# A change to a kernel

A Trainium2 kernel in raw Bass. Each change is traced through the code before it is run; then its result is given, and at the end why.

## The inputs

The reference program's inputs, by name, type and shape:

~~~text
x: float32 [8, 128, 128]
cond_8: float32 [8, 8]
L0_cond_W_base: float32 [128, 128]
L0_cond_b_base: float32 [128]
L0_cond_As: float32 [8, 16, 128]
L0_cond_Bs: float32 [8, 128, 16]
L0_ffn_router_w: float32 [8, 128]
L0_ffn_w1: float32 [8, 512, 128]
L0_ffn_b1: float32 [8, 512]
L0_ffn_w2: float32 [8, 128, 512]
L0_ffn_b2: float32 [8, 128]
L1_cond_W_up: float32 [8, 256, 128]
L1_cond_b_up: float32 [8, 256]
L1_cond_W_gate: float32 [8, 256, 128]
L1_cond_b_gate: float32 [8, 256]
L1_cond_W_down: float32 [8, 128, 256]
L1_cond_b_down: float32 [8, 128]
L1_ffn_Wg: float32 [128, 8]
L1_ffn_W1: float32 [8, 128, 512]
L1_ffn_b1: float32 [8, 512]
L1_ffn_W2: float32 [8, 512, 128]
L1_ffn_b2: float32 [8, 128]
~~~

## The kernel

This version passes the check below. Parts that the changes do not touch are left out, as marked.

~~~python
from contextlib import ExitStack
import numpy as np
import concourse.bass as bass
from concourse import mybir
P = 128
T, C = 1024, 128
NC = T // P
E = 8
R = 16
F = 512
NF = F // P
FW = F + NF
H = 256
K = 2
LORA_SCALE = 32.0 / R
RING = 4
WB_RING = 4
NB = K * T // P
NPAIR = NB + E - 1
# ... lines 20 to 26 stand in the diff
NEG = -3.0e38
F32 = mybir.dt.float32
BF16 = mybir.dt.bfloat16
I32 = mybir.dt.int32
I16 = mybir.dt.int16
U32 = mybir.dt.uint32
ALU = mybir.AluOpType
ACT = mybir.ActivationFunctionType
AX = mybir.AxisListType
_WIDTHS = [("ident", P), ("tri", P), ("iota", P), ("rev", E), ("pcol", 1), ("lt", NC * E), ("le", E),
           ("slotj", NPAIR), ("dval", K * NC), ("cval", NC), ("same", P), ("coarse", 2), ("steps", STEPS)]
# ... lines 38 to 46 left out
WU, WG, WD, BU, BG, BD = 0, H, 2 * H, 3 * H, 3 * H + 2, 3 * H + 4
CW = 3 * H + 5
def constants():
# ... lines 50 to 54 left out
    put("ident", np.eye(P))
    put("tri", p[:, None] < p[None, :])
    put("iota", p[None, :])
    put("rev", E - np.arange(E)[None, :])
    put("pcol", p[:, None])
# ... lines 60 to 67 left out
    put("dval", (P * c + T * k).reshape(1, -1))
    put("cval", P * np.arange(NC)[None, :])
    put("same", p[:, None] // NJ == p[None, :] // NJ)
    put("coarse", (p[:, None] % NJ + 1 + NJ * np.arange(2)[None, :]) * DIGITS[0])
    put("steps", (p[:, None] % NJ + 1) * np.array(DIGITS)[None, :])
    return t
def adaln_moe(nc, xT, x, first, second, rows, w1, w2, cond_w, gate_w, v1, c1, v2, consts, out):
    with ExitStack() as ctx:
        def sb(name, shape, dt=F32):
            return ctx.enter_context(nc.sbuf_tensor(name, shape, dt))
        def sem(name):
            return ctx.enter_context(nc.semaphore(name))
# ... lines 80 to 86 stand in the diff
        first_sb = sb("first_sb", [P, FIRST])
        bT_sb = first_sb[:, BO:BO + E * R]
        rt_sb = first_sb[:, RT:RT + E]
        cr_sb = first_sb[:, CR:CR + NC]
        wb_sb = first_sb[:, WB:WB + C]
        a_sb = first_sb[:, LA:LA + C]
        bb_sb = first_sb[:, BB:BB + 1]
        b_sb = sb("b_sb", [P, C])
        w1_sb = sb("w1_sb", [P, E * FW])
        w2_sb = sb("w2_sb", [P, E * NF * C])
# ... lines 97 to 99 left out
        v1_sb = sb("v1_sb", [P, E, F])
        c1_sb = sb("c1_sb", [P, E * NF])
        v2_sb = sb("v2_sb", [P, E, NF, C])
        c2b_sb = sb("c2b_sb", [P, E, C])
# ... lines 104 to 106 left out
        def const(name):
            a, b = _AT[name]
            return cst[:, a:b]
        tri = sb("tri", [P, P], BF16)
        iota = sb("iota", [P, P], BF16)
        ltle = sb("ltle", [P, NC * E + E], BF16)
        held = sb("held", [P, 1], BF16)
        ones = sb("ones", [P, P], BF16)
        same = sb("same", [P, P], BF16)
# ... lines 116 to 156 left out
        xs = sb("xs", [P, RING, C])
        w1_now = sb("w1_now", [P, WB_RING, FW])
        hT = sb("hT", [P, 2, F])
        y0 = sb("y0", [P, 3 * NC, C])
        yt = sb("yt", [P, 2, C])
        got = sb("got", [P, K, NC, C])
        xa = bsc[:].rearrange("p (c d) -> p c d", c=NC)
# ... lines 164 to 174 stand in the diff
        cexp = sb("cexp", [1, NC], I32)
        x1T = sb("x1T", [P, 2, P])
        su = sb("su", [P, 2, 2, P])
        hid = sb("hid", [P, 2, 2, P])
        dT = w_eff
        row = sb("row", [P, NC, ROW])
        sc = sb("sc", [P, NC, E])
        th = got[:, 0].rearrange("p c d -> p (c d)")
        scT = got[:, 1].rearrange("p c d -> p (c d)")
        reached = bsc[:].bitcast(BF16)[:, 0:T]
# ... lines 185 to 187 left out
        coarse_enough = sb("coarse_enough", [P, 2], BF16)
        enough = sb("enough", [P, 1], BF16)
        tau = sb("tau", [P, 1])
        thr = sb("thr", [P, 1])
        ahead = sb("ahead", [P, 1])
        gteq = sb("gteq", [P, 2, NC * E], BF16)
        pe_ = sb("pe_", [P, NC, E])
        pg_ = sb("pg_", [P, NC, E])
        past = sb("past", [P, NC, E])
        posi = sb("posi", [P, NC * E], I16)
# ... lines 198 to 200 left out
        hlf1h = sb("hlf1h", [P, NC * E, NH], BF16)
        hlfv = sb("hlfv", [P, NC, E, 2, NH], BF16)
        idx1 = sb("idx1", [P, E * NH], I32)
        xg = sb("xg", [P, E * NH, ROW])
        xsT = xg[:].rearrange("p i r -> p (i r)")[:, 0:NB * P]
        xgT = sb("xgT", [P, 2, CAP])
        h1T = sb("h1T", [P, 2, NF, CAP])
        yb = sb("yb", [P, 2, NH, C])
        Y1_RING = NC // NH
        y1 = x_sb[:].rearrange("p (r h) c -> p r h c", h=NH)
        in_first, in_xT, in_const, in_second, in_w1, in_w2, in_x, in_cw = (sem(n) for n in (
            "in_first", "in_xT", "in_const", "in_second", "in_w1", "in_w2", "in_x", "in_cw"))
        in_gw, in_v, in_crow, in_b2, in_c2b = sem("in_gw"), sem("in_v"), sem("in_crow"), sem("in_b2"), sem("in_c2b")
        dve = sem("dve_steps")
        consts_ready = sem("consts_ready")
        cexp_ready = sem("cexp_ready")
        cr2_ready, m1_ready, m1s_ready, g_ready, gmat_ready, logits = (sem(n) for n in (
            "cr2_ready", "m1_ready", "m1s_ready", "g_ready", "gmat_ready", "logits"))
        bsc_ready, w_summed, w_eff_ready, cols_ready = (sem(n) for n in (
            "bsc_ready", "w_summed", "w_eff_ready", "cols_ready"))
        hlf1h_ready, hlfv_ready = sem("hlf1h_ready"), [sem("hlfv_ready_0"), sem("hlfv_ready_1")]
        blk1h_ready, blkv_ready = sem("blk1h_ready"), [sem("blkv_ready_0"), sem("blkv_ready_1")]
        projected, c_tok_ready, rows0_written = sem("projected"), sem("c_tok_ready"), sem("rows0_written")
        mask_ready, prefix, onehots, slots = (sem(n) for n in ("mask_ready", "prefix", "onehots", "slots"))
        idx_ready, exi_ready, shift_ready, exp_ready = (sem(n) for n in (
            "idx_ready", "exi_ready", "shift_ready", "exp_ready"))
        held_in, held_ready, sidx_ready, pairm_ready, y0_cleared, yt_ready = (sem(n) for n in (
            "held_in", "held_ready", "sidx_ready", "pairm_ready", "y0_cleared", "yt_ready"))
        gathered = [sem(f"gathered_{q}") for q in range(RING)]
        x_turned, xsT_ready, w1_now_ready, h_ready, hT_ready, y_ready, y_kept, scattered, xa_ready = (
            sem(n) for n in ("x_turned", "xsT_ready", "w1_now_ready", "h_ready", "hT_ready",
                             "y_ready", "y_kept", "scattered", "xa_ready"))
        PIECES = [(0, 1), (1, 4), (4, NC)]
        got_in = [sem(f"got_in_{h}") for h in range(len(PIECES))]
        x1_ready, x1_turned, x1T_ready, upgate, silu_ready, hid_ready, down, dT_ready = (sem(n) for n in (
            "x1_ready", "x1_turned", "x1T_ready", "upgate", "silu_ready", "hid_ready", "down", "dT_ready"))
        d_turned, row_ready, logits1, tanh_ready, scT_ready, s_turned, sc_ready, rows1_written = (sem(n) for n in (
            "d_turned", "row_ready", "logits1", "tanh_ready", "scT_ready", "s_turned", "sc_ready", "rows1_written"))
        enough_ready, counted, tau_ready, tau_spread, gteq_ready, prefix1, onehot1, slots1, idx1_ready = (sem(n) for n in (
            "enough_ready", "counted", "tau_ready", "tau_spread", "gteq_ready", "prefix1", "onehot1", "slots1", "idx1_ready"))
        gathered1 = [sem(f"gathered1_{e}") for e in range(E)]
        added = [sem(f"added_{e}") for e in range(E)]
# ... lines 243 to 252 stand in the diff
            def load(dst, src, s):
                sp.dma_start(dst, src).then_inc(s, 16)
            load(first_sb[:], first, in_first)
            load(xT_sb[:], xT, in_xT)
            load(cst[:], consts, in_const)
            load(b_sb[:], second, in_second)
            load(crow_sb[:], rows[:, CNR:CNR + NC * E], in_crow)
            load(w1_sb[:], w1, in_w1)
            W2H = 6 * NF * C
            load(w2_sb[:, 0:W2H], w2[:, 0:W2H], in_w2)
# ... lines 263 to 266 left out
            load(w2_sb[:, W2H:], w2[:, W2H:], in_w2)
            load(b2_sb[:], rows[:, B2R:B2R + E * C].to_broadcast([P, E * C]), in_b2)
# ... lines 269 to 274 left out
            for e in range(E):
# ... lines 276 to 278 left out
                load(v1_sb[:, e], v1[:, e * F:(e + 1) * F], in_v)
                load(v2_sb[:, e].rearrange("p f c -> p (f c)"), v2[:, e * NF * C:(e + 1) * NF * C], in_v)
            load(x_sb[:], x.rearrange("(c p) d -> p c d", p=P), in_x)
            load(c2b_sb[:].rearrange("p e c -> p (e c)"), rows[:, C2R:C2R + E * C].to_broadcast([P, E * C]), in_c2b)
            sp.wait_ge(scattered, NB * 16)
            for h, (c0, c1_) in enumerate(PIECES):
# ... lines 285 to 296 stand in the diff
                sp.wait_ge(out_ready, g + 1)
                load(out.rearrange("(c p) d -> p c d", p=P)[:, 4 * g:4 * g + 4], x1[:, 4 * g:4 * g + 4], out_done)
            sp.wait_ge(out_done, 32)
        @block.gpsimd
        def _(pool):
            pool.wait_ge(idx_ready, 1)
# ... lines 303 to 310 left out
            def scatter(b):
                pool.wait_ge(y_kept, min(b + E, NPAIR))
                pool.indirect_dma_start(out=picked, out_offset=rows_at(sidx, b), in_=y0[:, b],
# ... lines 314 to 316 left out
                gather(b)
                if b == LAG:
                    pool.wait_ge(sidx_ready, 1)
                if b >= LAG:
                    scatter(b - LAG)
            for b in range(NB - LAG, NB):
# ... lines 323 to 330 stand in the diff
                    i = e * NH + h
                    pool.indirect_dma_start(out=xg[:, i], out_offset=None, in_=rows1,
                                            in_offset=rows_at(idx1, i)).then_inc(gathered1[e], 16)
            def add(e):
                for h in range(NH):
                    pool.wait_ge(y1_kept, NH * e + h + 1)
                    i = e * NH + h
                    pool.indirect_dma_start(out=plane[e], out_offset=rows_at(idx1, i), in_=y1[:, e % Y1_RING, h],
                                            in_offset=None).then_inc(added[e], 16)
            pool.wait_ge(hlf1h_ready, 1)
            pool.tensor_tensor(hlfv[:, :, :, 1], hlf1h[:].rearrange("p (c e) h -> p c e h", e=E),
                               const("cval").unsqueeze(2).unsqueeze(3).to_broadcast([P, NC, E, NH]), ALU.mult).then_inc(hlfv_ready[1], 1)
# ... lines 343 to 352 stand in the diff
            ident = const("ident")
            def keep_warm(out_bank, n):
                for _ in range(n):
                    pe.matmul(out_bank[:], ones[:], ones[:].unsqueeze(1).to_broadcast([P, 4, P]), start=True, stop=True)
            pe.wait_ge(consts_ready, 1)
            keep_warm(bank[7], 6)
            pe.wait_ge(in_first, 16)
            pe.matmul(bank[0][:, 0:E], bT_sb, rt_sb, start=True, stop=True).then_inc(m1_ready, 1)
            keep_warm(bank[7], 1)
            rt_all = rt_sb.unsqueeze(1).to_broadcast([P, NC, E])
# ... lines 363 to 365 left out
            pe.matmul(bank[1][:, NC * E:2 * NC * E], bb_sb.to_broadcast([P, P]), rt_all, start=True, stop=True).then_inc(g_ready, 1)
            keep_warm(bank[7], 3)
            pe.wait_ge(in_xT, 16)
            pe.wait_ge(gmat_ready, 1)
            for c in range(NC):
                mm = pe.matmul(bank[4][:, E * c:E * c + E], xT_sb[:, P * c:P * c + P], gmat[:, 0, c], start=True, stop=True)
            mm.then_inc(logits, 1)
            pe.wait_ge(in_const, 16)
            for g in range(2):
                pe.matmul(bank[2 + g][:], wb_sb, ident.unsqueeze(1).to_broadcast([P, 4, P]), start=True, stop=False)
# ... lines 376 to 378 left out
            def project(g):
                pe.wait_ge(w_eff_ready, g + 1)
                for c in range(4 * g, 4 * g + 4):
                    mm = pe.matmul(bank[5 + g][:, P * (c % 4):P * (c % 4) + P], xT_sb[:, P * c:P * c + P],
                                   w_eff[:, P * c:P * c + P], start=True, stop=True)
                mm.then_inc(projected, 1)
            def running_counts(out_ap, m, width, last=True):
                pe.matmul(out_ap[:, 0:NC * width], tri[:], m[:, 0:NC * width], start=True, stop=False)
                for d in range(1, NC):
                    pe.matmul(out_ap[:, d * width:NC * width], ones[:], m[:, 0:(NC - d) * width],
                              start=False, stop=last and d == NC - 1)
# ... lines 390 to 393 left out
            pe.matmul(bank[0][0:NC * E, 0:1], m0, ones[:, 0:1], start=True, stop=True).then_inc(held_in, 1)
# ... lines 395 to 405 left out
            for i in range(K * NC):
                mm = pe.matmul(bank[1][:, 0:2 * NB], slot1h[:, :, i], blkv[:, i].rearrange("p v b -> p (v b)"),
                               start=(i == 0), stop=(i == K * NC - 1))
            mm.then_inc(slots, 1)
            keep_warm(bank[3], 24)
            def turn_x(b):
# ... lines 412 to 414 left out
                pe.transpose(bank[b % 2][:, 0:P], xs[:, b % RING], ident).then_inc(x_turned, 1)
# ... lines 416 to 418 left out
            def up(j):
# ... lines 420 to 424 left out
                for f in range(NF):
                    mm = pe.matmul(bank[2 + j % 2][:, P * f:P * f + P], w1_now[:, j % WB_RING, P * f:P * f + P],
                                   xsT[:, bass.ds((j - e) * P, P)], start=True, stop=True)
                mm.then_inc(h_ready, 1)
            def down0(j):
# ... lines 430 to 433 left out
                for f in range(NF):
                    mm = pe.matmul(bank[6 + j % 2][:, 0:C], hT[:, j % 2, P * f:P * f + P],
                                   w2_sb[:, bass.ds(e * (NF * C) + f * C, C)], start=(f == 0), stop=(f == NF - 1))
                mm.then_inc(y_ready, 1)
# ... lines 438 to 452 left out
            def turn_x1(b):
# ... lines 454 to 456 left out
                pe.transpose(bank[0][:, 0:P], x1[:, b], ident).then_inc(x1_turned, 1)
            def up_gate(b):
# ... lines 459 to 461 left out
                for m in range(4):
                    mm = pe.matmul(bank[2 + b % 2][:, P * m:P * m + P], cw_sb[:, b, P * m:P * m + P], x1T[:, b % 2],
                                   start=True, stop=True)
                mm.then_inc(upgate, 1)
            def down1(b):
# ... lines 467 to 469 left out
                for h in range(2):
                    mm = pe.matmul(bank[4 + b % 2][:, 0:P], cw_sb[:, b, WD + P * h:WD + P * h + P],
                                   hid[:, b % 2, h], start=(h == 0), stop=(h == 1))
                mm.then_inc(down, 1)
            def turn_d(b):
                pe.wait_ge(dT_ready, b + 1)
                if b >= 1:
                    pe.wait_ge(row_ready, b)
                pe.transpose(bank[6][:, 0:P], dT[:, P * b:P * b + P], ident).then_inc(d_turned, 1)
                if b >= 2:
                    pe.wait_ge(tanh_ready, b - 1)
                pe.matmul(bank[(7, 1)[b % 2]][:, 0:P], gw_sb[:], dT[:, P * b:P * b + P],
                          start=True, stop=True).then_inc(logits1, 1)
            pe.wait_ge(in_gw, 32)
            for b in range(NC + 3):
                if b < NC:
                    turn_x1(b)
                if 0 <= b - 1 < NC:
                    up_gate(b - 1)
                if 0 <= b - 2 < NC:
# ... lines 490 to 520 stand in the diff
                                   hlfv[:, c, e].rearrange("p v h -> p (v h)"), start=(c == 0), stop=(c == NC - 1))
                mm.then_inc(slots1, 1)
            def turn_xg(e):
                pe.wait_ge(gathered1[e], 16 * NH)
                if e >= 1:
                    pe.wait_ge(xgT_ready, e)
# ... lines 527 to 590 stand in the diff
            act.wait_ge(cr2_ready, 1)
            for c in range(NC):
                act.activation(bsc[:, C * c:C * c + C], b_sb[:], ACT.Identity, scale=cr2[:, c:c + 1]).then_inc(bsc_ready, 1)
            act.wait_ge(in_const, 16)
            act.activation(cols0, const("iota").unsqueeze(2).to_broadcast([P, P, K * NC]), ACT.Copy).then_inc(cols_ready, 1)
            for g in range(2):
                act.wait_ge(w_summed, g + 1)
                act.activation(w_eff[:, 512 * g:512 * g + 512], bank[2 + g][:], ACT.Copy).then_inc(w_eff_ready, 1)
            for g in range(2):
                act.wait_ge(projected, g + 1)
                act.activation(c_tok[:, 4 * g:4 * g + 4].rearrange("p c d -> p (c d)"), bank[5 + g][:], ACT.Copy).then_inc(c_tok_ready, 1)
            act.wait_ge(blk1h_ready, 1)
            act.activation(blkv[:, :, 0], blk1h[:], ACT.Identity, scale=const("pcol")).then_inc(blkv_ready[0], 1)
# ... lines 604 to 607 left out
            act.activation(cols1, const("iota").unsqueeze(2).to_broadcast([P, P, K * NC]), ACT.Copy).then_inc(cols_ready, 1)
            def take_x(b):
                act.wait_ge(x_turned, b + 1)
                act.activation(xsT[:, P * b:P * b + P], bank[b % 2][:, 0:P], ACT.Identity, bias=bb_sb).then_inc(xsT_ready, 1)
            def take_h(j):
# ... lines 613 to 615 left out
                for f in range(NF):
                    ins = act.activation(hT[:, j % 2, P * f:P * f + P], bank[2 + j % 2][:, P * f:P * f + P], ACT.Relu,
                                         bias=w1_now[:, j % WB_RING, F + f:F + f + 1])
                ins.then_inc(hT_ready, 1)
# ... lines 620 to 625 left out
            for h, (c0, c1_) in enumerate(PIECES):
                act.dma_start(got[:, 1, c0:c1_], picked.rearrange("(k c p) d -> k p c d", p=P, k=K)[1, :, c0:c1_]).then_inc(got_in[h], 16)
            def take_x1(b):
# ... lines 629 to 631 left out
                act.activation(x1T[:, b % 2], bank[0][:, 0:P], ACT.Copy).then_inc(x1T_ready, 1)
            def silu(b):
# ... lines 634 to 636 left out
                for h in range(2):
                    ins = act.activation(su[:, b % 2, h], bank[2 + b % 2][:, P * h:P * h + P], ACT.Silu,
                                         bias=cw_sb[:, b, BU + h:BU + h + 1])
                ins.then_inc(silu_ready, 1)
            def take_d(b):
                act.wait_ge(down, b + 1)
                act.activation(dT[:, P * b:P * b + P], bank[4 + b % 2][:, 0:P], ACT.Identity,
                               bias=cw_sb[:, b, BD:BD + 1]).then_inc(dT_ready, 1)
            def take_row(b):
                act.wait_ge(d_turned, b + 1)
                act.activation(row[:, b, 0:C], bank[6][:, 0:P], ACT.Copy).then_inc(row_ready, 1)
            def squash(b):
                act.wait_ge(logits1, b + 1)
                act.activation(th[:, P * b:P * b + P], bank[(7, 1)[b % 2]][:, 0:P], ACT.Tanh, scale=0.5).then_inc(tanh_ready, 1)
# ... lines 651 to 657 left out
                if 0 <= b - 3 < NC:
                    take_row(b - 3)
                    squash(b - 3)
            for g in range(2):
                act.wait_ge(s_turned, g + 1)
                first_of_each = bank[2 + g][:].rearrange("p (c e j) -> p c e j", c=4, j=NJ)[:, :, :, 0]
# ... lines 664 to 697 stand in the diff
            def link(ins):
                done[0] = done[0] + 1
                ins.then_inc(dve, 1)
                v.wait_ge(dve, done[0])
            def bc(ap, dim, n):
                return ap.unsqueeze(dim).to_broadcast([*ap.shape[:dim], n, *ap.shape[dim:]])
            def int_sum(out_ap, in_ap):
                with nc.allow_low_precision(reason="integers, exact in float32"):
                    return v.tensor_reduce(out_ap, in_ap, AX.X, ALU.add)
            v.memset(ones[:], 1.0).then_inc(consts_ready, 1)
            v.wait_ge(in_first, 16)
            v.tensor_scalar(cr2[:], cr_sb, LORA_SCALE, None, ALU.mult).then_inc(cr2_ready, 1)
            v.wait_ge(cr2_ready, 1)
            v.wait_ge(m1_ready, 1)
            v.tensor_tensor(m1s[:], bc(bank[0][:, 0:E], 1, NC), bc(cr2[:], 2, E), ALU.mult).then_inc(m1s_ready, 1)
# ... lines 713 to 715 left out
            v.tensor_copy(tri[:], const("tri"))
            v.tensor_copy(same[:], const("same"))
            v.memset(tau[:], 0.0)
            v.tensor_copy(iota[:], const("iota"))
# ... lines 720 to 722 left out
            link(v.tensor_tensor(lg[:].rearrange("p c e -> p (c e)"), bank[4][:, 0:NC * E],
                                 gmat[:, 1].rearrange("p c e -> p (c e)"), ALU.add))
            for k in range(K):
                src = (lg, lg2)[k]
                link(v.tensor_reduce(top[:, k], src[:], AX.X, ALU.max))
                link(v.tensor_tensor(eq[:], src[:], bc(top[:, k], 2, E), ALU.is_equal))
# ... lines 729 to 733 left out
            v.tensor_tensor(mask[:], sel[:, 0], sel[:, 1], ALU.add).then_inc(mask_ready, 1)
# ... lines 735 to 737 left out
            v.tensor_tensor(shifted[:], lg[:], bc(top[:, 0], 2, E), ALU.subtract).then_inc(shift_ready, 1)
# ... lines 739 to 744 left out
            v.tensor_tensor(blk1h[:], bc(iota[:, 0:NB], 1, K * NC), bc(blk[:], 2, NB), ALU.is_equal).then_inc(blk1h_ready, 1)
            v.wait_ge(blk1h_ready, 1)
            v.tensor_tensor(blkv[:, :, 1], blk1h[:], bc(const("dval"), 2, NB), ALU.mult).then_inc(blkv_ready[1], 1)
            v.wait_ge(cols_ready, 1)
            v.tensor_tensor(slot1h[:], cols0, bc(loc[:], 1, P), ALU.is_equal).then_inc(onehots, 1)
# ... lines 750 to 752 left out
            link(v.tensor_tensor(passed[:], cb[:], const("iota")[:, 0:E], ALU.add))
            link(v.tensor_tensor(pairc[:], bc(passed[:], 1, NPAIR), bc(const("iota")[:, 0:NPAIR], 2, E), ALU.is_lt))
# ... lines 755 to 760 left out
            v.tensor_scalar(gidx[:], sidx[:], T - 1, None, ALU.bitwise_and).then_inc(idx_ready, 1)
# ... lines 762 to 764 left out
            def take_w1(j):
# ... lines 766 to 768 left out
                v.tensor_copy(w1_now[:, j % WB_RING], w1_sb[:, bass.ds(e * FW, FW)]).then_inc(w1_now_ready, 1)
# ... lines 770 to 775 left out
            v.memset(y0[:, 0:NB], 0.0).then_inc(y0_cleared, 1)
# ... lines 777 to 779 left out
            v.tensor_tensor(pairm[:], paire[:], pairx[:], ALU.is_equal).then_inc(pairm_ready, 1)
# ... lines 781 to 785 left out
            v.tensor_scalar(cexp[:], cmax[:], -1.0, float(E), ALU.mult, ALU.add).then_inc(cexp_ready, 1)
            def keep(j):
                e = expert[j]
                v.wait_ge(y_ready, j + 1)
                v.tensor_tensor(yt[:, j % 2], bank[6 + j % 2][:, 0:C], b2_sb[:, bass.ds(e * C, C)],
                                ALU.add).then_inc(yt_ready, 1)
# ... lines 792 to 795 left out
                v.scalar_tensor_tensor(at_b, yt[:, j % 2], pairm[:, j:j + 1], at_b, ALU.mult, ALU.add).then_inc(y_kept, 1)
# ... lines 797 to 813 left out
            def add_first(c):
# ... lines 815 to 817 left out
                v.scalar_tensor_tensor(xa[:, c], got[:, 0, c], wt[:, 0, c:c + 1], x_sb[:, c], ALU.mult, ALU.add).then_inc(xa_ready, 1)
            def add_second(c):
                v.wait_ge(xa_ready, c + 1)
                v.scalar_tensor_tensor(x1[:, c], got[:, 1, c], wt[:, 1, c:c + 1], xa[:, c], ALU.mult, ALU.add).then_inc(x1_ready, 1)
            def gate_up(b):
# ... lines 823 to 825 left out
                for h in range(2):
                    ins = v.scalar_tensor_tensor(hid[:, b % 2, h], bank[2 + b % 2][:, P * (2 + h):P * (3 + h)],
                                                 cw_sb[:, b, BG + h:BG + h + 1], su[:, b % 2, h], ALU.add, ALU.mult)
                ins.then_inc(hid_ready, 1)
            def score_batch(b):
                v.wait_ge(tanh_ready, b + 1)
                now = scT[:, P * b:P * b + P]
                v.tensor_scalar(now, th[:, P * b:P * b + P], 1.0, 0.5, ALU.add, ALU.mult).then_inc(scT_ready, 1)
                v.wait_ge(scT_ready, b + 1)
                for i in range(2):
                    v.tensor_scalar(reached[:, P * i:P * i + P], now, const("coarse")[:, i:i + 1], None, ALU.is_ge, ALU.add,
# ... lines 837 to 856 left out
            steps = const("steps")
            link(v.tensor_reduce(coarse_sum[:], coarse_n[:], AX.X, ALU.add))
            v.tensor_scalar(coarse_enough[:], coarse_sum[:], float(CAP), None, ALU.is_ge).then_inc(enough_ready, 1)
            v.wait_ge(cols_ready, 2)
            for s in range(STEPS):
                if s:
                    link(v.tensor_scalar(reached, scT, thr[:], None, ALU.is_ge, ALU.add, accum_out=count[:]))
                    v.tensor_scalar(enough[:], count[:], float(CAP), None, ALU.is_ge).then_inc(enough_ready, 1)
                early = s + 2 < STEPS
                if early:
# ... lines 867 to 874 stand in the diff
                    link(v.tensor_tensor(thr[:], tau[:], steps[:, s + 1:s + 2], ALU.add))
# ... lines 876 to 882 stand in the diff
            ins = v.tensor_tensor(at, sc[:], bc(tau_all, 1, NC), ALU.is_equal)
            ins.then_inc(gteq_ready, 1)
            v.wait_ge(gteq_ready, 1)
# ... lines 886 to 899 stand in the diff
                v.tensor_tensor(one1[:, e % 2], cols1[:, :, 0:NC], bc(loc1[:, e], 1, P),
                                ALU.is_equal).then_inc(onehot1, 1)
            def index(e):
# ... lines 903 to 946 stand in the diff
    import concourse.bacc as _bacc
    from concourse.bass_utils import run_bass_kernel_spmd as _run
    a = np.asarray
    table = constants()
    xf = a(x).reshape(T, C)
    parts = (P, E, F // P, C)
# ... lines 953 to 956 left out
        a(L1_cond_b_down).reshape(E, P, 1)], axis=2)
    laid_out = {
        "xT": xf.T,
        "x": xf,
        "first": np.concatenate([
            a(L0_cond_Bs).transpose(1, 0, 2).reshape(C, E * R), a(L0_ffn_router_w).T,
            np.repeat(a(cond_8).T, R, axis=0), a(L0_cond_W_base), a(L0_cond_As).reshape(E * R, C),
            a(L0_cond_b_base).reshape(C, 1)], axis=1),
        "second": a(L0_cond_Bs).transpose(0, 2, 1).reshape(E * R, C),
        "w1": np.concatenate([a(L0_ffn_w1).transpose(2, 0, 1), a(L0_ffn_b1).reshape(E, NF, P).transpose(2, 0, 1)],
# ... lines 967 to 969 left out
        "w2": a(L0_ffn_w2).transpose(2, 0, 1).reshape(NF, P, E, C).transpose(1, 2, 0, 3).reshape(P, E * NF * C),
        "cond_w": cond_w,
        "gate_w": np.repeat(a(L1_ffn_Wg), NJ, axis=1),
        "v1": a(L1_ffn_W1).transpose(1, 0, 2).reshape(C, E * F),
        "c1": a(L1_ffn_b1).reshape(E, NF, P).transpose(2, 0, 1).reshape(P, E * NF),
        "v2": a(L1_ffn_W2).reshape(E, NF, P, C).transpose(2, 0, 1, 3).reshape(P, E * NF * C),
# ... lines 976 to 988 left out
~~~

## The check

Each version is built for the chip and then run in the instruction-level simulator with its race detector on. The run must end, and the outputs must be finite and agree with the reference within bounds. A version can fail by a data race, a semaphore race, a deadlock, NaN or inf, wrong values, a read of memory that it has not written, or a refusal by the build. The simulator fills memory that was never written with NaN and refuses most reads of bytes that still belong to an earlier tile.

## Change 1, to the kernel above

~~~diff
--- before.py
+++ after.py
@@ -20,7 +20,8 @@
 CAP = 256
 NH = CAP // P
 ROW = C + E
-PLANES = 6
+SPARSE = 6
+DENSE = E - SPARSE
 NJ = P // E
 DIGITS = [2.0 ** -(5 + 4 * s) for s in range(6)]
 STEPS = len(DIGITS)
@@ -80,7 +81,7 @@
         rows0 = nc.dram_tensor("rows0", (T, C), F32).ap()
         rows1 = nc.dram_tensor("rows1", (T, ROW), F32).ap()
         picked = nc.dram_tensor("picked", (K * T, C), F32).ap()
-        plane = [nc.dram_tensor(f"plane{e}", (T, C), F32).ap() for e in range(PLANES)]
+        plane = [nc.dram_tensor(f"plane{e}", (T, C), F32).ap() for e in range(SPARSE)]
         bank = [ctx.enter_context(nc.psum_tensor(f"bank{i}", [P, 512], F32)) for i in range(8)]
         xT_sb = sb("xT_sb", [P, T])
         x_sb = sb("x_sb", [P, NC, C])
@@ -164,11 +165,9 @@
         cols0 = y0[:, 0:NC].rearrange("p c d -> p (c d)").bitcast(BF16).rearrange("p (s i) -> p s i", i=K * NC)
         cols1 = xT_sb[:].bitcast(BF16).rearrange("p (s i) -> p s i", i=K * NC)
         zero = y0[:, 0:NC].rearrange("p c d -> p (c d)")
-        iota_t = y0[:, NC:2 * NC].rearrange("p c d -> p (c d)")
-        spread1h = [w2_sb[:, 2 * T:3 * T], w2_sb[:, 3 * T:4 * T],
-                    y0[:, 2 * NC:3 * NC].rearrange("p c d -> p (c d)"), hT[:].rearrange("p r f -> p (r f)")]
-        idx1f = sb("idx1f", [P, (E - PLANES) * NH])
-        part = [(w1_sb, w2_sb)[e // 4][:, T * (e % 4):T * (e % 4) + T] for e in range(PLANES)]
+        yd = w2_sb[:, 2 * T:4 * T].rearrange("p (e c d) -> p e c d", e=DENSE, c=NC)
+        wd = sb("wd", [P, NC, DENSE])
+        part = [(w1_sb, w2_sb)[e // 4][:, T * (e % 4):T * (e % 4) + T] for e in range(SPARSE)]
         x1 = c_tok
         carg = sb("carg", [1, NC, E])
         cmax = sb("cmax", [1, NC])
@@ -243,10 +242,16 @@
         xg_turned, xgT_ready, h1_ready, h1T_ready, y1_ready, y1_kept, y1_sent = (sem(n) for n in (
             "xg_turned", "xgT_ready", "h1_ready", "h1T_ready", "y1_ready", "y1_kept", "y1_sent"))
         zero_ready, zeroed, out_ready, out_done = sem("zero_ready"), sem("zeroed"), sem("out_ready"), sem("out_done")
-        part_in = [sem(f"part_in_{e}") for e in range(PLANES)]
-        iota_ready, spread_ready, summed = sem("iota_ready"), sem("spread_ready"), sem("summed")
-        AHEAD = 4
+        part_in = [sem(f"part_in_{e}") for e in range(SPARSE)]
+        yd_kept = sem("yd_kept")
         GATHERS_AHEAD = 5
+        CHUNKS = T // CAP
+        HEAD = 6
+        UNITS = DENSE * CHUNKS + SPARSE
+        unit = [(True, SPARSE + d // CHUNKS, d % CHUNKS) for d in range(DENSE * CHUNKS)]
+        unit[HEAD:HEAD] = [(False, e, 0) for e in range(SPARSE)]
+        TAIL = range(HEAD + SPARSE, UNITS)
+        UP_BANKS = (4, 5, 2, 3)
         block = ctx.enter_context(nc.Block())
         @block.sync
         def _(sp):
@@ -285,12 +290,12 @@
                 load(got[:, 0, c0:c1_], picked.rearrange("(k c p) d -> k p c d", p=P, k=K)[0, :, c0:c1_], got_in[h])
             sp.wait_ge(x1_ready, NC)
             sp.wait_ge(zero_ready, 1)
-            for e in range(PLANES):
+            for e in range(SPARSE):
                 load(plane[e].rearrange("(p r) d -> p (r d)", p=P), zero, zeroed)
             sp.wait_ge(row_ready, NC)
             sp.wait_ge(sc_ready, 2)
             load(rows1.rearrange("(c p) d -> p c d", p=P), row[:], rows1_written)
-            for e in range(PLANES):
+            for e in range(SPARSE):
                 sp.wait_ge(added[e], 16 * NH)
                 load(part[e].rearrange("p (c d) -> p c d", d=C), plane[e].rearrange("(c p) d -> p c d", p=P), part_in[e])
             for g in range(2):
@@ -323,8 +328,6 @@
                 scatter(b)
             pool.wait_ge(got_in[0], 32)
             pool.memset(zero, 0.0).then_inc(zero_ready, 1)
-            pool.iota(iota_t, [[1, T]], base=0, channel_multiplier=0,
-                      allow_small_or_imprecise_dtypes=True).then_inc(iota_ready, 1)
             def gather1(e):
                 pool.wait_ge(idx1_ready, e + 1)
                 for h in range(NH):
@@ -343,10 +346,10 @@
             pool.wait_ge(rows1_written, 16)
             for e in range(GATHERS_AHEAD):
                 gather1(e)
-            pool.wait_ge(zeroed, 16 * PLANES)
-            for e in range(PLANES):
+            pool.wait_ge(zeroed, 16 * SPARSE)
+            for e in range(SPARSE):
                 add(e)
-                if e + GATHERS_AHEAD < E:
+                if e + GATHERS_AHEAD < SPARSE:
                     gather1(e + GATHERS_AHEAD)
         @block.tensor
         def _(pe):
@@ -490,31 +493,38 @@
                     down1(b - 2)
                 if 0 <= b - 3 < NC:
                     turn_d(b - 3)
-            for c in range(NC):
-                pe.wait_ge(scT_ready, c + 1)
-                mm = pe.transpose(bank[2 + c // 4][:, P * (c % 4):P * (c % 4) + P], scT[:, P * c:P * c + P], ident)
-                if c % 4 == 3:
-                    mm.then_inc(s_turned, 1)
-            pe.wait_ge(enough_ready, 1)
-            for i in range(2):
-                mm = pe.matmul(bank[4][:, 0:1], same[:], coarse_enough[:, i:i + 1], start=(i == 0), stop=(i == 1))
-            mm.then_inc(counted, 1)
-            for s in range(1, STEPS):
+            def turn_scores(g):
+                for c in range(4 * g, 4 * g + 4):
+                    pe.wait_ge(scT_ready, c + 1)
+                    mm = pe.transpose(bank[2 + g][:, P * (c % 4):P * (c % 4) + P], scT[:, P * c:P * c + P], ident)
+                mm.then_inc(s_turned, 1)
+            def count_experts(s):
                 pe.wait_ge(enough_ready, s + 1)
-                pe.matmul(bank[4][:, 0:1], same[:], enough[:], start=True, stop=True).then_inc(counted, 1)
-            pe.wait_ge(tau_ready, 1)
-            pe.transpose(bank[5][:, 0:P], tau[:].to_broadcast([P, P]), ident).then_inc(tau_spread, 1)
-            pe.wait_ge(gteq_ready, 1)
-            running_counts(bank[2][:, 0:NC * E], gteq[:, 0], E)
-            for d in range(NC):
-                pe.matmul(bank[3][:, 0:NC * E], ones[:], gteq[:, 0, d * E:(d + 1) * E].unsqueeze(1).to_broadcast([P, NC, E]),
-                          start=(d == 0), stop=False)
-            for d in range(1, NC):
-                pe.matmul(bank[3][:, d * E:NC * E], ones[:], gteq[:, 1, 0:(NC - d) * E], start=False, stop=False)
-            pe.matmul(bank[3][:, 0:NC * E], tri[:], gteq[:, 1], start=False, stop=True).then_inc(prefix1, 1)
+                if s == 0:
+                    for i in range(2):
+                        mm = pe.matmul(bank[1][:, 0:1], same[:], coarse_enough[:, i:i + 1], start=(i == 0), stop=(i == 1))
+                else:
+                    mm = pe.matmul(bank[1][:, 0:1], same[:], enough[:], start=True, stop=True)
+                mm.then_inc(counted, 1)
+            def spread_tau():
+                pe.wait_ge(tau_ready, 1)
+                pe.transpose(bank[0][:, 0:P], tau[:].to_broadcast([P, P]), ident).then_inc(tau_spread, 1)
+            def count_ahead():
+                pe.wait_ge(gteq_ready, 1)
+                gt_out, at_out = bank[1][:, P:P + NC * E], bank[0][:, P:P + NC * E]
+                running_counts(gt_out, gteq[:, 0], E)
+                for d in range(NC):
+                    pe.matmul(at_out, ones[:], gteq[:, 0, d * E:(d + 1) * E].unsqueeze(1).to_broadcast([P, NC, E]),
+                              start=(d == 0), stop=False)
+                for d in range(1, NC):
+                    pe.matmul(at_out[:, d * E:NC * E], ones[:], gteq[:, 1, 0:(NC - d) * E], start=False, stop=False)
+                pe.matmul(at_out, tri[:], gteq[:, 1], start=False, stop=True).then_inc(prefix1, 1)
             def find_slots(e):
                 pe.wait_ge(onehot1, e + 1)
-                if e:
+                if e == 0:
+                    for hlfv_part in hlfv_ready:
+                        pe.wait_ge(hlfv_part, 1)
+                else:
                     pe.wait_ge(idx1_ready, e)
                 for c in range(NC):
                     mm = pe.matmul(bank[1][:, 0:2 * NH], one1[:, e % 2, :, c],
@@ -527,64 +537,90 @@
                 for h in range(NH):
                     mm = pe.transpose(bank[0][:, P * h:P * h + P], xg[:, e * NH + h, 0:C], ident)
                 mm.then_inc(xg_turned, 1)
-            def up1(e, h):
-                pe.wait_ge(xgT_ready, e + 1)
-                u = 2 * e + h
-                if u >= 3:
-                    pe.wait_ge(h1T_ready, 2 * (u - 3) + 2)
+            def up1(n, h):
+                dense, e, q = unit[n]
+                rows_in = dT[:, CAP * q:CAP * q + CAP] if dense else xgT[:, e % 2]
+                if not dense:
+                    pe.wait_ge(xgT_ready, e + 1)
+                u = 2 * n + h
+                if u in (2, 3):
+                    pe.wait_ge(sc_ready, u - 1)
+                if u >= 4:
+                    pe.wait_ge(h1T_ready, 2 * (u - 4) + 2)
                 for f in range(2):
                     fc = 2 * h + f
-                    mm = pe.matmul(bank[2 + u % 3][:, CAP * f:CAP * f + CAP], v1_sb[:, e, P * fc:P * fc + P],
-                                   xgT[:, e % 2], start=True, stop=True)
+                    mm = pe.matmul(bank[UP_BANKS[u % 4]][:, CAP * f:CAP * f + CAP], v1_sb[:, e, P * fc:P * fc + P],
+                                   rows_in, start=True, stop=True)
                 mm.then_inc(h1_ready, 1)
-            def down_e(e):
-                pe.wait_ge(h1T_ready, 4 * (e + 1))
+            def down_e(n, h):
+                dense, e, q = unit[n]
+                pe.wait_ge(h1T_ready, 4 * (n + 1))
+                if n == 0:
+                    pe.wait_ge(row_ready, NC)
+                if n >= 2:
+                    if n - 2 < HEAD:
+                        pe.wait_ge(yd_kept, n - 1)
+                    else:
+                        pe.wait_ge(y1_ready, NH * (n - 2 - HEAD) + h + 1)
+                for f in range(NF):
+                    mm = pe.matmul(bank[6 + n % 2][:, C * h:C * h + C], h1T[:, n % 2, f, P * h:P * h + P],
+                                   v2_sb[:, e, f], start=(f == 0), stop=(f == NF - 1))
+                mm.then_inc(y1_sent, 1)
+            pe.wait_ge(in_v, 16 * 2 * E)
+            up1(0, 0)
+            turn_scores(0)
+            count_experts(0)
+            up1(0, 1)
+            turn_scores(1)
+            count_experts(1)
+            up1(1, 0)
+            down_e(0, 0)
+            down_e(0, 1)
+            count_experts(2)
+            up1(1, 1)
+            up1(2, 0)
+            down_e(1, 0)
+            count_experts(3)
+            down_e(1, 1)
+            up1(2, 1)
+            up1(3, 0)
+            count_experts(4)
+            down_e(2, 0)
+            down_e(2, 1)
+            up1(3, 1)
+            count_experts(5)
+            up1(4, 0)
+            spread_tau()
+            down_e(3, 0)
+            count_ahead()
+            down_e(3, 1)
+            up1(4, 1)
+            up1(5, 0)
+            find_slots(0)
+            down_e(4, 0)
+            find_slots(1)
+            down_e(4, 1)
+            find_slots(2)
+            up1(5, 1)
+            find_slots(3)
+            down_e(5, 0)
+            find_slots(4)
+            down_e(5, 1)
+            find_slots(5)
+            turn_xg(0)
+            up1(HEAD, 0)
+            turn_xg(1)
+            up1(HEAD, 1)
+            for n in range(HEAD + 1, UNITS):
+                e = n - HEAD
+                if e + 1 < SPARSE:
+                    turn_xg(e + 1)
+                up1(n, 0)
                 for h in range(NH):
-                    if e >= 1:
-                        pe.wait_ge(y1_ready, NH * (e - 1) + h + 1)
-                    for f in range(NF):
-                        mm = pe.matmul(bank[6 + h][:, 0:C], h1T[:, e % 2, f, P * h:P * h + P],
-                                       v2_sb[:, e, f], start=(f == 0), stop=(f == NF - 1))
-                    mm.then_inc(y1_sent, 1)
-            def spread_out(e):
-                for h in range(NH):
-                    n = (e - PLANES) * NH + h
-                    pe.wait_ge(spread_ready, n + 1)
-                    pe.wait_ge(y1_kept, NH * e + h + 1)
-                    for c in range(NC):
-                        mm = pe.matmul(bank[(1, 5)[c // 4]][:, P * (c % 4):P * (c % 4) + P], spread1h[n][:, P * c:P * c + P],
-                                       y1[:, e % Y1_RING, h], start=(n == 0 and c % 4 == 0), stop=(n == (E - PLANES) * NH - 1 and c % 4 == 3))
-                        if n == (E - PLANES) * NH - 1 and c % 4 == 3:
-                            mm.then_inc(summed, 1)
-            pe.wait_ge(in_v, 16 * 2 * E)
-            keep_warm(bank[7], 6)
-            for hlfv_part in hlfv_ready:
-                pe.wait_ge(hlfv_part, 1)
-            for e in range(AHEAD):
-                find_slots(e)
-                keep_warm(bank[7], 3)
-            turn_xg(0)
-            up1(0, 0)
-            find_slots(AHEAD)
-            up1(0, 1)
-            find_slots(AHEAD + 1)
-            turn_xg(1)
-            find_slots(AHEAD + 2)
-            down_e(0)
-            up1(1, 0)
-            turn_xg(2)
-            up1(1, 1)
-            find_slots(AHEAD + 3)
-            for e in range(2, E):
-                if e + 1 < E:
-                    turn_xg(e + 1)
-                up1(e, 0)
-                down_e(e - 1)
-                up1(e, 1)
-                if e > PLANES:
-                    spread_out(e - 1)
-            down_e(E - 1)
-            spread_out(E - 1)
+                    down_e(n - 1, h)
+                up1(n, 1)
+            for h in range(NH):
+                down_e(UNITS - 1, h)
         @block.scalar
         def _(act):
             act.wait_ge(in_second, 16)
@@ -664,34 +700,32 @@
                 act.activation(sc[:, 4 * g:4 * g + 4], first_of_each, ACT.Copy)
                 act.activation(row[:, 4 * g:4 * g + 4, C:ROW], first_of_each, ACT.Copy).then_inc(sc_ready, 1)
             act.activation(scrap[:], bb_sb, ACT.Gelu)
-            act.wait_ge(hlf1h_ready, 1)
-            act.activation(hlfv[:, :, :, 0].rearrange("p c e h -> p (c e) h"), hlf1h[:], ACT.Identity,
-                           scale=const("pcol")).then_inc(hlfv_ready[0], 1)
             def take_xg(e):
                 act.wait_ge(xg_turned, e + 1)
                 if e >= 2:
-                    act.wait_ge(h1_ready, 2 * (e - 1))
+                    act.wait_ge(h1_ready, 2 * (HEAD + e - 1))
                 act.activation(xgT[:, e % 2], bank[0][:, 0:CAP], ACT.Copy).then_inc(xgT_ready, 1)
-            def gelu(e, h):
-                if e >= 2:
-                    act.wait_ge(y1_sent, NH * (e - 1))
-                act.wait_ge(h1_ready, 2 * e + h + 1)
+            def gelu(n, h):
+                e = unit[n][1]
+                if n >= 2:
+                    act.wait_ge(y1_sent, NH * (n - 1))
+                act.wait_ge(h1_ready, 2 * n + h + 1)
                 for f in range(2):
                     fc = 2 * h + f
-                    act.activation(h1T[:, e % 2, fc], bank[2 + (2 * e + h) % 3][:, CAP * f:CAP * f + CAP],
+                    act.activation(h1T[:, n % 2, fc], bank[UP_BANKS[(2 * n + h) % 4]][:, CAP * f:CAP * f + CAP],
                                    ACT.Gelu, bias=c1_sb[:, e * NF + fc:e * NF + fc + 1]).then_inc(h1T_ready, 1)
-            take_xg(0)
-            gelu(0, 0)
-            gelu(0, 1)
-            take_xg(1)
-            gelu(1, 0)
-            take_xg(2)
-            gelu(1, 1)
-            for e in range(2, E):
-                if e + 1 < E:
-                    take_xg(e + 1)
-                for h in range(2):
-                    gelu(e, h)
+            def take_yd(n):
+                _, e, q = unit[n]
+                act.wait_ge(y1_sent, NH * n + NH)
+                act.activation(yd[:, e - SPARSE, NH * q:NH * q + NH], bank[6 + n % 2][:, 0:NH * C], ACT.Copy).then_inc(yd_kept, 1)
+            for n in range(UNITS):
+                gelu(n, 0)
+                if 1 <= n <= HEAD:
+                    take_yd(n - 1)
+                e = n - HEAD + 1
+                gelu(n, 1)
+                if 0 <= e < SPARSE:
+                    take_xg(e)
         @block.vector
         def _(v):
             done = [0]
@@ -867,8 +901,8 @@
                     link(v.tensor_tensor(ahead[:], tau[:], steps[:, s + 1:s + 2], ALU.add))
                 v.wait_ge(counted, s + 1)
                 if early:
-                    v.scalar_tensor_tensor(thr[:], bank[4][:, 0:1], DIGITS[s], ahead[:], ALU.mult, ALU.add)
-                ins = v.scalar_tensor_tensor(tau[:], bank[4][:, 0:1], DIGITS[s], tau[:], ALU.mult, ALU.add)
+                    v.scalar_tensor_tensor(thr[:], bank[1][:, 0:1], DIGITS[s], ahead[:], ALU.mult, ALU.add)
+                ins = v.scalar_tensor_tensor(tau[:], bank[1][:, 0:1], DIGITS[s], tau[:], ALU.mult, ALU.add)
                 if s + 1 < STEPS:
                     link(ins)
                 if s + 2 == STEPS:
@@ -876,7 +910,7 @@
             ins.then_inc(tau_ready, 1)
             v.wait_ge(tau_spread, 1)
             v.wait_ge(sc_ready, 2)
-            tau_all = bank[5][:, 0:P].rearrange("p (e j) -> p e j", j=NJ)[:, :, 0]
+            tau_all = bank[0][:, 0:P].rearrange("p (e j) -> p e j", j=NJ)[:, :, 0]
             gt = gteq[:, 0].rearrange("p (c e) -> p c e", e=E)
             at = gteq[:, 1].rearrange("p (c e) -> p c e", e=E)
             v.tensor_tensor(gt, sc[:], bc(tau_all, 1, NC), ALU.is_gt)
@@ -886,14 +920,17 @@
             link(v.tensor_tensor(pg_[:], gt, at, ALU.add))
             link(v.tensor_scalar(past[:], pg_[:], -float(T), float(T), ALU.mult, ALU.add))
             v.wait_ge(prefix1, 1)
-            link(v.tensor_tensor(pg_[:], bank[2][:, 0:NC * E].rearrange("p (c e) -> p c e", e=E), gt, ALU.mult))
+            link(v.tensor_tensor(pg_[:], bank[1][:, P:P + NC * E].rearrange("p (c e) -> p c e", e=E), gt, ALU.mult))
             v.tensor_tensor(pg_[:], pg_[:], past[:], ALU.add)
-            link(v.tensor_tensor(pe_[:], bank[3][:, 0:NC * E].rearrange("p (c e) -> p c e", e=E), at, ALU.mult))
+            link(v.tensor_tensor(pe_[:], bank[0][:, P:P + NC * E].rearrange("p (c e) -> p c e", e=E), at, ALU.mult))
             link(v.tensor_tensor(posi[:].rearrange("p (c e) -> p c e", e=E), pg_[:], pe_[:], ALU.add))
             v.tensor_scalar(half[:], posi[:], 7, None, ALU.logical_shift_right)
             link(v.tensor_scalar(loc1[:].rearrange("p e c -> p c e"), posi[:].rearrange("p (c e) -> p c e", e=E), P - 1, None,
                                  ALU.bitwise_and))
             v.tensor_tensor(hlf1h[:], bc(iota[:, 0:NH], 1, NC * E), bc(half[:], 2, NH), ALU.is_equal).then_inc(hlf1h_ready, 1)
+            v.wait_ge(hlf1h_ready, 1)
+            v.tensor_scalar(hlfv[:, :, :, 0].rearrange("p c e h -> p (c e) h"), hlf1h[:], const("pcol"), None,
+                            ALU.mult).then_inc(hlfv_ready[0], 1)
             def place(e):
                 if e >= 2:
                     v.wait_ge(slots1, e - 1)
@@ -903,44 +940,65 @@
                 v.wait_ge(slots1, e + 1)
                 int_sum(idx1[:, NH * e:NH * e + NH],
                         bank[1][:, 0:2 * NH].rearrange("p (v h) -> p h v", v=2)).then_inc(idx1_ready, 1)
-            def spread_rows():
-                v.wait_ge(idx1_ready, E)
-                v.wait_ge(iota_ready, 1)
-                link(v.tensor_copy(idx1f[:], idx1[:, PLANES * NH:E * NH]))
-                for n in range((E - PLANES) * NH):
-                    v.tensor_scalar(spread1h[n], iota_t, idx1f[:, n:n + 1], None, ALU.is_equal).then_inc(spread_ready, 1)
+            def with_bias(n, h):
+                v.wait_ge(y1_sent, NH * n + h + 1)
+                v.tensor_tensor(yb[:, n % 2, h], bank[6 + n % 2][:, C * h:C * h + C], c2b_sb[:, unit[n][1]],
+                                ALU.add).then_inc(y1_ready, 1)
+                v.wait_ge(y1_ready, NH * (n - HEAD) + h + 1)
             def score(e, h):
-                v.wait_ge(y1_sent, NH * e + h + 1)
                 if Y1_RING <= e:
                     v.wait_ge(added[e - Y1_RING], 16 * NH)
-                v.tensor_tensor(yb[:, e % 2, h], bank[6 + h][:, 0:C], c2b_sb[:, e], ALU.add).then_inc(y1_ready, 1)
-                v.wait_ge(y1_ready, NH * e + h + 1)
-                v.tensor_scalar(y1[:, e % Y1_RING, h], yb[:, e % 2, h], xg[:, e * NH + h, C + e:C + e + 1], None,
+                with_bias(HEAD + e, h)
+                v.tensor_scalar(y1[:, e % Y1_RING, h], yb[:, (HEAD + e) % 2, h], xg[:, e * NH + h, C + e:C + e + 1], None,
                                 ALU.mult).then_inc(y1_kept, 1)
             acc = x1[:].rearrange("p c d -> p (c d)")
             def take_part(e):
                 v.wait_ge(part_in[e], 16)
                 link(v.tensor_tensor(acc, acc, part[e], ALU.add))
+            def add_dense(d, c, src):
+                return v.scalar_tensor_tensor(x1[:, c], src, wd[:, c, d:d + 1], x1[:, c], ALU.mult, ALU.add)
+            def take_dense(d, chunks):
+                c0, c1_ = NH * chunks[0], NH * chunks[-1] + NH
+                v.wait_ge(yd_kept, CHUNKS * d + chunks[-1] + 1)
+                now = yd[:, d, c0:c1_]
+                link(v.tensor_tensor(now, now, bc(c2b_sb[:, SPARSE + d], 1, c1_ - c0), ALU.add))
+                for c in range(c0, c1_):
+                    ins = add_dense(d, c, yd[:, d, c])
+                link(ins)
             v.wait_ge(in_c2b, 16)
-            for e in range(E - 1):
+            for e in range(SPARSE):
                 place(e)
                 index(e)
-            place(E - 1)
-            for e in range(E):
+            link(v.scalar_tensor_tensor(wd[:], posi[:].rearrange("p (c e) -> p c e", e=E)[:, :, SPARSE:E], float(CAP),
+                                        sc[:, :, SPARSE:E], ALU.is_lt, ALU.mult))
+            for d in range(HEAD // CHUNKS):
+                take_dense(d, range(CHUNKS))
+            if HEAD % CHUNKS:
+                take_dense(HEAD // CHUNKS, range(HEAD % CHUNKS))
+            for e in range(SPARSE):
                 for h in range(NH):
                     score(e, h)
-                if e == 0:
-                    index(E - 1)
-                if e == 2:
-                    spread_rows()
                 if e >= 3:
                     take_part(e - 3)
-            for e in range(E - 3, PLANES):
+            for e in range(SPARSE - 3, SPARSE - 1):
                 take_part(e)
-            for g in range(2):
-                v.wait_ge(summed, g + 1)
-                v.tensor_tensor(acc[:, 512 * g:512 * g + 512], acc[:, 512 * g:512 * g + 512], bank[(1, 5)[g]][:],
-                                ALU.add).then_inc(out_ready, 1)
+            for n in TAIL:
+                _, e, q = unit[n]
+                if n == TAIL[-1]:
+                    v.wait_ge(part_in[SPARSE - 1], 16)
+                    for g in range(2):
+                        ins = v.tensor_tensor(acc[:, 512 * g:512 * g + 512], acc[:, 512 * g:512 * g + 512],
+                                              part[SPARSE - 1][:, 512 * g:512 * g + 512], ALU.add)
+                        if g == 0:
+                            ins.then_inc(out_ready, 1)
+                        else:
+                            link(ins)
+                for h in range(NH):
+                    with_bias(n, h)
+                    ins = add_dense(e - SPARSE, NH * q + h, yb[:, n % 2, h])
+                if n < TAIL[-1]:
+                    link(ins)
+            ins.then_inc(out_ready, 1)
 def kernel(x, cond_8, L0_cond_W_base, L0_cond_b_base, L0_cond_As, L0_cond_Bs, L0_ffn_router_w, L0_ffn_w1,
            L0_ffn_b1, L0_ffn_w2, L0_ffn_b2, L1_cond_W_up, L1_cond_b_up, L1_cond_W_gate, L1_cond_b_gate,
            L1_cond_W_down, L1_cond_b_down, L1_ffn_Wg, L1_ffn_W1, L1_ffn_b1, L1_ffn_W2, L1_ffn_b2):
~~~

### Trace

1. Hunks in order.
 - Constants: `PLANES` becomes `SPARSE = 6`, and `DENSE = 2`.
 - `plane` and `part` keep six entries. `iota_t`, `spread1h` and `idx1f` go. `yd` takes w2_sb columns 2048..4095, and `wd` is new.
 - Semaphores: `iota_ready`, `spread_ready`, `summed` go; `yd_kept` comes. `unit`, `HEAD = 6`, `TAIL`, `UP_BANKS` are new.
 - SP and GpSimd: loop bounds change and the iota goes.
 - PE: counting moves to banks 0 and 1, `up1` to banks 4, 5, 2, 3, `down_e` to bank 6 + n%2 with h as a column offset. The order is written by hand.
 - ACT: loses the hlfv product, gains `take_yd`.
 - DVE: reads banks 0 and 1, makes hlfv part 0, gains `wd`, `take_dense` and the tail.

2. Units. DENSE*CHUNKS = 8 and UNITS = 14. Units 0..3 are (expert 6, q 0..3), 4..5 are (7, 0..1), 6..11 are sparse experts 0..5, 12..13 are (7, 2..3). TAIL is 12, 13. Every dense chunk appears once.

3. Memory. `part[4]` and `part[5]` occupy w2_sb 0..2047, and `yd` 2048..4095, exactly E*NF*C = 4096. No overlap. The buffer trade is 16 bytes for 64.

4. Dense operands. `dT[:, CAP*q:...]` holds tokens on columns. PE has passed `pe.wait_ge(dT_ready, b + 1)` for b = 7 in `turn_d` before `up1(0, 0)`. Down output for (q, h) is token block 2q+h, which is how `yd` and `x1[:, c]` are indexed. `wd` is (posi < 256)*sc; unselected rows carry `past` = 1024, so weight 0. The arithmetic agrees.

5. `take_yd` writes a [P,2,128] output from a [P,256] input. The element counts and order agree. Whether the builder wants equal shapes is not printed; the kernel's matmuls mix [P,512] with [P,4,P], though that is another instruction. This stays a small open risk.

6. Are banks 2..5 free when `up1` takes them? u = 0, 1 use banks 4, 5, last read by `take_d`, covered by dT_ready 8. u = 2, 3 use banks 2, 3 after `pe.wait_ge(sc_ready, u - 1)`, so ACT has read the scores. For u >= 4 the wait is h1T_ready 2(u-4)+2: u = 4 asks 2, u = 12 asks 18, each the gelu of the bank's previous holder.

7. Counting banks. `count_experts(0)` writes bank 1, last used by logits of b = 7; enough_ready 1 follows `score_batch(7)`, which waits for tanh_ready 8. `count_ahead` writes bank 0 from column 128 after gteq_ready, hence after DVE has read `tau_all`. `prefix1` sits on the last matmul; the Trainium skill's TensorE page says matmuls complete in program order, so bank 1 is written too. `find_slots(0)` waits for onehot1, which DVE gives after reading both banks. `turn_xg(0)` needs a gather that needs idx1, later still.

8. Could the hand order deadlock? PE: `down_e(0, *)` asks h1T_ready 4, given by gelu(0,1). ACT at n=1 does gelu(1,0), then `take_yd(0)` with y1_sent 2, already issued before `up1(1, 1)`. `down_e(3, 0)` asks h1T 16 and yd_kept 2; `take_yd(1)` runs at ACT n=2 after y1_sent 4. `down_e(5, 0)` asks yd_kept 4, from ACT n=4. `take_xg(0)` comes after gelu(5,1), and `take_xg(1)` after gelu(6,1); PE issues turn_xg(0), up1(6,0), turn_xg(1), up1(6,1), which fits. At n=10, turn_xg(5) asks xgT_ready 5, from ACT n=9, and gathered1[5], which follows add(0). Add(0) needs score(0), fed by `down_e(6)`, already issued. No cycle.

9. DVE side. `index(5)` needs find_slots(5), whose PE predecessors need only ACT. `take_dense(1, range(2))` waits yd_kept 6, given at ACT n=6 after gelu(6,0), which needs gathered1[0] only. `score(4)` waits for added[0]. All progress. hlfv part 0 waits for its own `hlf1h_ready`; `const("pcol")` is loaded, and integers up to 127 fit bf16.

10. Tail. out_ready 1 follows the last part's addition to columns 0..511, and x1 blocks 0..3 get no further dense add. Unit 12 adds to blocks 4, 5 and links; the part add on 512..1023 links; unit 13 adds 6, 7 and signals. Nothing lost.

11. Bank 6 + n%2 for dense units. `take_yd(n)` waits `y1_sent, NH * n + NH`, both halves, and `down_e(n+2)` waits yd_kept n+1. PE and ACT never share the bank at once.

12. Bank 6 for sparse units: is the same true? For n = 6, PE issues `down_e(6, 0)` into `bank[6][:, 0:128]`, `mm.then_inc(y1_sent, 1)` reaches 13, and PE goes straight to `down_e(6, 1)` into `bank[6][:, 128:256]`. The waits of that second call are h1T_ready 28 and yd_kept 5, both already met. DVE's `with_bias(6, 0)` waits y1_sent >= 13 and then reads `bank[6][:, 0:128]`. Nothing orders this read against the four matmuls of h = 1: a PE write and a DVE read are open in one bank, all four quadrants.

13. Does the column offset excuse it? No. The Trainium skill's PSUM page measures that disjoint columns of one bank and quadrant still collide, with PSUM_COLLISION and wrong data, and says to guard by bank, not address. The removed text used `bank[6 + h][:, 0:C]`, so there the halves lay in separate banks.

14. The reuse repeats it. `down_e(8, 0)` waits `y1_ready, NH * (n - 2 - HEAD) + h + 1` = 1, so only the h = 0 read of unit 6 is finished; `with_bias(6, 1)` may still read bank 6 while the start matmul writes it. Its other wait, h1T_ready 36, comes from ACT and carries nothing about that DVE read. Units 7 through 13 share the pattern; 12 and 13 read by DVE likewise.

15. Weighing. Slots, values, waits for progress and buffers hold. The one unordered pair is the DVE read of one half-bank against the PE write of the other, present at every sparse unit whatever the timing. It shows in the run as a bank conflict provided the detector judges by bank; if it judges by bytes, the columns are disjoint, each reuse of a half waits for its own y1_ready, and the version would come through. The shape in step 5 ranks behind. The forecast is a data race of the PSUM bank kind.

Verdict before the run: it fails with a data race (chance of passing: 40 in 100).

### Result

The version failed with a data race.

~~~text
PsumBankConflict: PSUM bank conflict (core 0): DVE READ(bank6) and the earlier PE WRITE(bank6) both use PSUM bank 6, partitions 0-31, and nothing orders them: the earlier instruction is PE instruction #566 and engine DVE is only synchronized with PE instructions through #562.
Prior Instruction I-2260 :  PE Matmult out=[dt.float32@bank6_set+128:[[512, 128], [1, 128]]] in=[dt.float32@v2_sb_set+384:[[4096, 128], [1, 128]], dt.float32@h1T_set+896:[[2048, 128], [1, 128]]] start_tensor_calc=False stop_tensor_calc=True tile_size=(128, 128) tile_position=(0, 0)  update:S[y1_sent]++1
Current Instruction I-4006 : DVE TensorTensor wait:S[y1_sent]>=13 out=[dt.float32@yb_set:[[512, 128], [1, 128]]] in=[dt.float32@bank6_set:[[512, 128], [1, 128]], dt.float32@c2b_sb_set:[[1024, 128], [1, 128]]] op=AluOpType.add  update:S[y1_ready]++1
~~~

## Trying a fix

Steps 12 to 14 found this: DVE's read of bank 6 waits only for y1_sent 13, so PE #566, the second half's last matmul, is unordered. `with_bias` must wait for both halves, and `down_e` for both reads before reusing the bank.

~~~diff
--- before.py
+++ after.py
@@ -562,5 +562,5 @@
                         pe.wait_ge(yd_kept, n - 1)
                     else:
-                        pe.wait_ge(y1_ready, NH * (n - 2 - HEAD) + h + 1)
+                        pe.wait_ge(y1_ready, NH * (n - 2 - HEAD) + NH)
                 for f in range(NF):
                     mm = pe.matmul(bank[6 + n % 2][:, C * h:C * h + C], h1T[:, n % 2, f, P * h:P * h + P],
@@ -942,5 +942,5 @@
                         bank[1][:, 0:2 * NH].rearrange("p (v h) -> p h v", v=2)).then_inc(idx1_ready, 1)
             def with_bias(n, h):
-                v.wait_ge(y1_sent, NH * n + h + 1)
+                v.wait_ge(y1_sent, NH * n + NH)
                 v.tensor_tensor(yb[:, n % 2, h], bank[6 + n % 2][:, C * h:C * h + C], c2b_sb[:, unit[n][1]],
                                 ALU.add).then_inc(y1_ready, 1)
~~~

Unit 6 is now read after y1_sent 14, and unit 8 enters bank 6 after y1_ready 2, so neither direction stays open. PE issues both halves of a unit without needing a DVE read between them, so the stronger waits close no cycle. The counts stay within NH per unit. A second fault in the tail, which the first run may not have reached, is the main remaining risk. Chance of passing: 88 in 100.

The patched version passed the check.

The run confirms that with both waits raised the version passes; it was not run on a chip, and the `down_e` wait was not tested alone. The patch cures the fault. It gives up the overlap of one half's read with the other half's matmuls. Placing the halves of units 6 to 13 in `bank[6 + h]` instead, in `down_e` and `with_bias` alike, with `yd_kept` HEAD awaited at unit HEAD and each later half's write waiting for the preceding unit's read of that half, could keep it; that was not run.

## Why change 1 failed

The rule, from the message and the Trainium skill's PSUM page, is that two engines on one bank and quadrant need an order even at disjoint columns. In the passing kernel the halves of an expert lay in different banks, and a bank was rewritten only after its own `y1_ready`.

A chip would go wrong too wherever the read and the writes overlap in time (not run).

The trace in hindsight. The forecast was right; step 12 decided it, and step 13 cited the bank rule that applies.

Step 9 is false twice. "whose PE predecessors need only ACT": `count_ahead` waits on `gteq_ready`, and `find_slots` on `onehot1` and `idx1_ready`, all from DVE, and on `hlfv_ready`, partly from GpSimd. "needs gathered1[0] only": `gelu(6, 0)` also waits for `y1_sent` 10 and `h1_ready` 13.

The result settles two doubts: the detector judges by bank (step 15), and the `take_yd` shapes of step 5 build, since the version ran. Step 14's reuse behind one half's `y1_ready` is absent from the patched version; no message showed it.

To carry over. When a change packs two matmul outputs that had separate PSUM banks into column halves of one bank, check that every read of that bank by another engine is ordered, one way or the other, against every write to it in the same quadrant, since disjoint columns still collide.
